# A change to a kernel

A Trainium2 kernel in raw Bass. Each change is traced through the code before it is run; then its result is given, and at the end why.

## The inputs

The reference program's inputs, by name, type and shape:

~~~text
x: float32 [8192, 64]
adj: int32 [8192, 8192]
L0_gnn_W: float32 [2, 64, 64]
L0_gnn_lin_w: float32 [2, 128, 32]
L0_gnn_lin_b: float32 [2, 32]
L0_gnn_attn: float32 [2, 32, 1]
L0_gnn_mlp_w: float32 [192, 64]
L0_gnn_mlp_b: float32 [64]
L1_gnn_weight: float32 [128, 64]
L1_gnn_bias: float32 [64]
~~~

## The kernel

This version passes the check below. Parts that the changes do not touch are left out, as marked.

~~~python
import concourse.bass as bass
from concourse import mybir
from contextlib import ExitStack
FP32 = mybir.dt.float32
BF16 = mybir.dt.bfloat16
FP16 = mybir.dt.float16
FP8 = mybir.dt.float8e3
U16 = mybir.dt.uint16
I32 = mybir.dt.int32
U32 = mybir.dt.uint32
U8 = mybir.dt.uint8
ALU = mybir.AluOpType
ACT = mybir.ActivationFunctionType
AX = mybir.AxisListType
RMAX = bass.bass_isa.ReduceOp.max
P = 128
N = 8192
C = 64
CE = C + 1
HID = 32
T = N // P
# ... lines 22 to 25 left out
NCH = N // CHJ
# ... lines 27 to 29 left out
IT = RG // P
NG = N // RG
NT = NG * NCH
PB = CHJ * RG // (4 * P)
LU = QC * NT
WC = 3 * CE
WF = 2 * CE
WO = WC
WR = WC + WF + 1
MC = 2 * C + 1
HC = 2 * C + 2
# ... lines 41 to 45 left out
WTOP = 512.0
YTOP = 4.0
# ... lines 48 to 54 stand in the diff
def w32(buf):
    return buf.bitcast(U32)
class Chain:
    def __init__(self, eng, sem):
        self.eng, self.sem, self.k = eng, sem, 0
    def step(self, ins):
        self.k += 1
        ins.then_inc(self.sem, 1)
        self.eng.wait_ge(self.sem, self.k)
    def mark(self, ins):
        self.k += 1
        ins.then_inc(self.sem, 1)
    def sync(self):
        self.eng.wait_ge(self.sem, self.k)
def gnn_program(nc, x, adj, w, lin_w, lin_b, attn, mlp_w, mlp_b, w1, bias1, out):
    ctx = ExitStack()
    with ctx:
        def sb(name, shape, dt):
            return ctx.enter_context(nc.sbuf_tensor(name, shape, dt))
        def sem(name):
            return ctx.enter_context(nc.semaphore(name))
# ... lines 76 to 82 stand in the diff
        hw = sb("hw", [P, T, CE], FP32)
        ub = [sb(f"ub{i}", [P, RG], FP32) for i in range(2)]
        parts = sb("parts", [P, IT * 5 * CE], FP32)
        av = sb("av", [P, IT, CE], FP32)
        bb = sb("bb", [P, IT, CE], FP32)
        att = sb("att", [P, IT, C], FP32)
        po = sb("po", [P, IT, CE], FP32)
# ... lines 90 to 97 left out
        expv = sb("expv", [P, T, 2], FP32)
# ... lines 99 to 112 left out
        wcat = sb("wcat", [P, 4 * HC], FP32)
# ... lines 114 to 124 left out
        mlpb = sb("mlpb", [P, C], FP32)
        b1b = sb("b1b", [P, C], FP32)
        region = sb("region", [P, 94 * KB], U8)
        bank = [ctx.enter_context(nc.psum_tensor(f"bank{i}", [P, 512], FP32)) for i in range(8)]
        def at(off, n, dt):
            return region[:, off:off + n].bitcast(dt)
# ... lines 131 to 142 stand in the diff
        cen, x2b = spare[0], spare[1:3]
        lin = parts[0:C, 0:128].rearrange("p (l k h) -> p l k h", l=2, k=2)
        linp = parts[0:C, 128:256].rearrange("p (l k h) -> p l k h", l=2, k=2)
        wtd = parts[0:C, 256:512].rearrange("p (l c) -> p l c", l=2)
        atb = parts[:, 512:576].rearrange("p (l h) -> p l h", l=2)
        lbb = parts[:, 576:640].rearrange("p (l h) -> p l h", l=2)
        lbp = parts[:, 640:704].rearrange("p (l h) -> p l h", l=2)
        scratch = wsplit[:, :, :].rearrange("p t c -> p (t c)")
        hn = scratch[:, 0:2 * T * C].bitcast(FP32).rearrange("p (t c) -> p t c", c=C)
        hcat0 = scratch[:, 2 * T * C:4 * T * C].bitcast(FP16).rearrange("p (t c) -> p t c", c=2 * C)
        ln0 = sm[:, :].rearrange("p (s t) -> p s t", t=T)
# ... lines 154 to 158 left out
        xg = [stg[i][:, :, 2:] for i in range(2)]
        woff = wsplit[:, :, :].bitcast(FP16)
        wf16 = wsplit[:, :, :].rearrange("p t c -> p (t c)")[:, 0:T * MC].bitcast(FP16).rearrange("p (t c) -> p t c", c=MC)
        acc_on = [bank[it // 2][:, (it % 2) * WC:(it % 2 + 1) * WC] for it in range(IT)]
        acc_off = [bank[4 + it // 3][:, (it % 3) * WF:(it % 3 + 1) * WF] for it in range(IT)]
        acc_m = [[bank[3 * h + it // 3][:, (it % 3) * MC:(it % 3 + 1) * MC] for it in range(IT)] for h in range(2)]
# ... lines 165 to 170 stand in the diff
        def grp(k):
            return slice(IT * k, IT * k + IT)
        def quarter(k):
            return slice(16 * k, 16 * k + 16)
        def dgrp(d, k):
            return d.rearrange("p (t c) -> p t c", c=C)[:, grp(k), :]
        def pairs(ap):
            return ap.rearrange("p (q b) c -> p q (b c)", b=2)
        def wide(v, n=C):
            return v.unsqueeze(2).to_broadcast([P, IT, n])
        def wide16(v):
            return v.unsqueeze(2).to_broadcast([P, 16, C])
# ... lines 183 to 203 stand in the diff
        on_out = [sem(f"on_sums_taken{l}") for l in range(2)]
        off_out = [sem(f"off_sums_taken{l}") for l in range(2)]
        adj_in = [sem(f"adj_loaded{i}") for i in range(NA)]
        c_st = [sem(f"codes_stored{i}") for i in range(NP)]
        coded, pairs_r, packed_r, tp_done, p_in = sem("coded"), sem("pairs_packed"), sem("packed"), sem("codes_transposed"), sem("codes_taken")
# ... lines 209 to 251 stand in the diff
                    if n == 0:
                        for i in range(NP):
                            sp.wait_ge(c_st[i], 16 * len(range(i, NT, NP)))
                    sp.dma_start(pt[M % NP], codes_d[n]).then_inc(c_in[M % NP], 16)
# ... lines 256 to 264 left out
            def _(pool):
# ... lines 266 to 273 left out
                pool.wait_ge(const, 5 + QC)
                nc.gpsimd.affine_select(out=identf[:, :], in_=identf[:, :], compare_op=ALU.not_equal, fill=1.0,
                                        base=0, pattern=[[-1, P]], channel_multiplier=1).then_inc(const, 1)
                pool.wait_ge(const, 6 + QC)
                nc.gpsimd.tensor_copy(identb[:, :], identf[:, :]).then_inc(const, 1)
                nc.gpsimd.tensor_copy(identh[:, :], identf[:, :]).then_inc(const, 1)
                def store_u(X):
                    l, k = X // NG, X % NG
# ... lines 282 to 288 stand in the diff
                    pool.dma_start(ub[G % 2][:, :], u_d[l, g * RG:(g + 1) * RG].partition_broadcast(P)).then_inc(ub_in[G % 2], 16)
                def load_h0(E):
                    pool.wait_ge(h0_st, 16 * 4)
# ... lines 292 to 310 stand in the diff
                for k in range(NG):
# ... lines 312 to 322 stand in the diff
                        load_u(e + 2)
# ... lines 324 to 326 left out
                    pool.dma_start(dgrp(m1_d, e), xg[X % 2]).then_inc(m_st[X % 2], 16)
# ... lines 328 to 331 left out
                    load_h0(e + 2)
# ... lines 333 to 350 stand in the diff
                        load_u(NG + e + 2)
# ... lines 352 to 366 left out
            def _(act):
# ... lines 368 to 380 left out
                def take_ht(X, tb):
# ... lines 382 to 384 left out
                    nc.scalar.activation(hT[X % 2][:, :], tb[:, :].bitcast(FP16), ACT.Copy, accum_out=hsum[:, X:X + 1]).then_inc(hT_r, 1)
                def products(X, r, pb):
                    nt = min(3, IT - 3 * r)
                    t0 = IT * (X % NG) + 3 * r
# ... lines 389 to 395 stand in the diff
                        act.wait_ge(m_st[X % 2], 16 * ((X - NG) // 2))
                    if r == 0:
                        act.wait_ge(w_on, NCH)
                        act.wait_ge(w_off, NCH)
                    nc.scalar.activation(hw[:, t0:t0 + nt, 0:C], pv[:, :, 0:C], ACT.Copy, scale=hq[:, 0, 1:2])
                    nc.scalar.activation(stg[X % 2][:, 3 * r:3 * r + nt, :], pv[:, :, C:HC], ACT.Copy, scale=hq[:, 0, 1:2]).then_inc(mm_out, 1)
# ... lines 402 to 405 left out
                def ramps(l, n, q):
                    U = LU * l + 4 * n + q
                    g, c = n // NCH, n % NCH
                    G = NG * l + g
# ... lines 410 to 417 stand in the diff
                        act.wait_ge(bv_r, 1)
                    if q == 0 and g == 0 and l == 1:
                        act.wait_ge(d_r, NG + c + 1)
                    sv = onb[U % NS].rearrange("k (i b) -> k b i", b=2)
                    for b in range(2):
                        t = c * TC + 2 * q + b
                        last = nc.scalar.activation(sv[:, b, :], ub[G % 2][:, :], ACT.Relu, bias=bigv[l][:, t:t + 1], scale=BIG)
                    last.then_inc(sgn, 1)
                def take_codes(n):
                    act.wait_ge(tp_done, n + 1)
                    if n >= NP:
                        act.wait_ge(off_r, 4 * (n - NP) + 4)
                        act.wait_ge(c_st[n % NP], 16 * (n // NP))
                    nc.scalar.activation(pt[n % NP].bitcast(U16), tpb[:, :].bitcast(U16), ACT.Copy).then_inc(p_in, 1)
                def store_codes(n):
                    act.wait_ge(p_in, n + 1)
                    act.dma_start(codes_d[n], pt[n % NP]).then_inc(c_st[n % NP], 16)
                def scaled_sums(e):
                    if e > 0:
                        act.wait_ge(red, e)
                    for it in range(IT):
# ... lines 439 to 441 left out
                        nc.scalar.activation(part5[:, it, 0:3, :], acc_on[it].rearrange("p (j c) -> p j c", c=CE), ACT.Copy,
                                             scale=rowf[:, t, 0:1]).then_inc(on_out[0], 1)
                    for it in range(IT):
                        if it % 3 == 0:
                            act.wait_ge(off_sum, 3 * e + it // 3 + 1)
                        t = IT * e + it
                        nc.scalar.activation(part5[:, it, 3:5, :], acc_off[it].rearrange("p (j c) -> p j c", c=CE), ACT.Copy,
                                             scale=rowf[:, t, 1:2]).then_inc(off_out[0], 1)
# ... lines 450 to 455 stand in the diff
                    high0(k)
                for k in range(NG + 1):
                    if k < NG:
                        take_ht(k, bank[6 + k % 2])
# ... lines 460 to 477 stand in the diff
                    if g > 1 and r < 2:
# ... lines 479 to 498 left out
                for n in range(1, NT):
# ... lines 500 to 505 stand in the diff
                for g in range(NG):
                    act.wait_ge(o_r, g + 1)
                    act.dma_start(out_v[g], pairs(fin[g % 2])).then_inc(o_st[g % 2], 16)
# ... lines 509 to 511 left out
            def _(dve):
                ec = Chain(dve, ech)
                bc = Chain(dve, bch)
                sc = Chain(dve, sch)
                lc = Chain(dve, lch)
                mc = Chain(dve, mch)
                wc = Chain(dve, wch)
                def norm_root(ch, var, y, t, hv):
# ... lines 520 to 526 left out
                    for i in range(3):
                        ch.sync()
                        ch.mark(nc.vector.tensor_tensor(t, y, y, ALU.mult))
                        ch.sync()
                        ch.mark(nc.vector.tensor_tensor(t, t, hv, ALU.mult))
                        ch.sync()
# ... lines 533 to 541 stand in the diff
                    lc.mark(nc.vector.tensor_reduce(ln0[:, 1, quarter(k)], hw[:, quarter(k), 0:C], AX.X, ALU.add))
                def normal(k):
                    lc.sync()
# ... lines 545 to 551 left out
                def low(X):
                    dve.wait_ge(hi_r, X - NG + 1)
                    nc.vector.scalar_tensor_tensor(hcat[X % 2][:, :, C:], hb[X % 2][:, :, :], hq[:, 0, 0:1], hcat[X % 2][:, :, 0:C],
                                                   ALU.mult, ALU.subtract).then_inc(cat_r, 1)
                def columns_0(k, r):
                    nt = min(3, IT - 3 * r)
                    t0 = IT * k + 3 * r
                    pv = bank[3 * (k % 2) + r][:, 0:nt * HC].rearrange("p (t c) -> p t c", c=HC)
# ... lines 560 to 567 stand in the diff
                def biased_0():
                    dve.wait_ge(u_r, 3 * NG)
                    nc.vector.tensor_scalar(bigv[0][:, :], vu[:, 0, :], cb[:, 0:1], BIG, ALU.add, ALU.mult).then_inc(bv_r, 1)
                def columns_out(X):
                    k = X % NG
                    s = stg[X % 2]
                    dve.wait_ge(mm_out, 3 * X + 3)
                    dve.wait_ge(u_st[X % 2], 16 * ((X - NG) // 2 + 4))
                    bc.sync()
                    nc.vector.tensor_copy(vu[:, :, grp(k)].rearrange("p s t -> p t s"), s[:, :, 0:2]).then_inc(u_r, 1)
                    bc.mark(nc.vector.tensor_scalar(bigv[1][:, grp(k)], s[:, :, 0], cb[:, 1:2], BIG, ALU.add, ALU.mult))
# ... lines 579 to 585 stand in the diff
                    wc.mark(nc.vector.tensor_reduce(cb[:, :], lbp, AX.X, ALU.add))
                    nc.vector.tensor_reduce(la[:, :, :], linp, AX.X, ALU.add).then_inc(la_s, 1)
                def w_turned():
                    dve.wait_ge(wt_p, 1)
# ... lines 590 to 595 stand in the diff
                    wc.sync()
                    dve.wait_ge(const, 8 + QC)
                    nc.vector.tensor_reduce(wmx[:, 0, 0:1], wcat[:, 0:NW], AX.X, ALU.max, apply_absolute_value=True).then_inc(wx_r, 1)
# ... lines 599 to 663 left out
                def split_first(l):
                    on, off = expv[:, 0:2, 0:1].to_broadcast([P, 2, CE]), expv[:, 0:2, 1:2].to_broadcast([P, 2, CE])
                    part = [wsplit[:, 0:2, j * CE:(j + 1) * CE] for j in range(3)]
                    hi, lo = woff[:, 0:2, WO:WO + CE], woff[:, 0:2, WO + CE:WO + WF]
                    full, rest, small = av[:, 0:2, :], bb[:, 0:2, :], po[:, 0:2, :]
# ... lines 669 to 683 left out
                    sc.sync()
                    sc.mark(nc.vector.tensor_tensor(rest, full, part[0], ALU.subtract))
                    nc.vector.tensor_tensor(lo, small, hi, ALU.subtract).then_inc(w_first, 1)
# ... lines 687 to 705 stand in the diff
                    on = w32(onb[U % NS])
                    nc.vector.scalar_tensor_tensor(on, on, word(BITS[q]), w32(pt[(NT * l + n) % NP]), ALU.bitwise_and,
                                                   ALU.bitwise_and).then_inc(on_r, 1)
                def off_mask(l, n, q):
# ... lines 710 to 715 stand in the diff
                def codes_in(n):
                    M = NT + n
                    dve.wait_ge(c_in[M % NP], 16 * (M // NP + 1 - len(range(M % NP, NT, NP))))
                def convert(n, h):
# ... lines 720 to 740 stand in the diff
                    bc.mark(nc.vector.tensor_reduce(hs[:, :], hsum[:, NG * l:NG * (l + 1)], AX.X, ALU.add))
                def h_spread(l):
                    bc.sync()
                    nc.vector.tensor_copy(hsb, hs[:, :].to_broadcast([P, P])).then_inc(hs_r, 1)
                def mean_out(l):
                    dve.wait_ge(mw_p, l + 1)
                    ec.sync()
                    nc.vector.tensor_scalar(meanw[:, 0:C], tpb[:, 0:C], hq[:, 0, 1:2] if l else winv, 1.0 / N, ALU.mult, ALU.mult).then_inc(mw_r, 1)
# ... lines 749 to 759 left out
                def sums_out(E):
# ... lines 761 to 768 left out
                    for i in range(3):
                        nt = min(3, IT - 3 * i)
# ... lines 771 to 838 left out
                for k in range(NG):
# ... lines 840 to 843 left out
                    if k == 1:
                        convert(0, 0)
                    if k == 2:
                        convert(0, 1)
# ... lines 848 to 876 stand in the diff
                    if g > 0 and r == 2:
# ... lines 878 to 882 left out
                    if n == 2:
# ... lines 884 to 890 stand in the diff
                        denominators(g - 1)
# ... lines 892 to 898 left out
                    if g > 0 and r == 2:
# ... lines 900 to 913 stand in the diff
                        exp_arg(g - 1)
                    if g > 1 and r == 2:
                        columns_out(NG + g - 2)
# ... lines 917 to 924 left out
                sums_out(e)
# ... lines 926 to 942 stand in the diff
                max_parts(1)
                max_row(2)
                max_out(2, hmx[:, 1, :])
# ... lines 946 to 958 stand in the diff
                    E = NG + e
                    dve.wait_ge(h_r, E + 1)
                    dve.wait_ge(tT, 2 * NG)
                    dve.wait_ge(g_tT, e) if e else None
# ... lines 963 to 1016 left out
                def y_and_base(e, half, pb):
                    pv = pb[:, :].rearrange("p (t s c) -> p t s c", s=2, c=C)
# ... lines 1019 to 1034 left out
                def split_y(c):
                    dve.wait_ge(q_out, 2 * c + 2)
                    lc.sync()
                    if c > 0:
                        dve.wait_ge(w_y, c)
                    mc.sync()
                    mc.step(nc.vector.tensor_tensor(yb, hw[:, grp(c), 0:C], wide(ymul[:, grp(c)]), ALU.mult))
                    mc.step(nc.vector.tensor_copy(wf16[:, grp(c), 0:C], yb))
                    nc.vector.tensor_tensor(wf16[:, grp(c), C:2 * C], yb, wf16[:, grp(c), 0:C], ALU.subtract).then_inc(w_y, 1)
                for n in range(NT):
# ... lines 1045 to 1054 stand in the diff
                        mean_out(1)
                    if g > 0:
# ... lines 1057 to 1096 left out
                    if g > 1 and r == 5:
                        low_3(g - 2)
# ... lines 1099 to 1106 stand in the diff
                        if r == 1:
# ... lines 1108 to 1253 left out
            def _(pe):
# ... lines 1255 to 1285 left out
                def transpose_codes(n):
                    pe.wait_ge(packed_r, n + 1)
                    if n > 0:
                        pe.wait_ge(p_in, n)
                    claim_b7()
                    src = packed.bitcast(BF16).rearrange("p (t k) -> p t k", t=IT)
                    for it in range(IT):
                        last = nc.tensor.transpose(tpb[:, :].bitcast(BF16)[:, it * P:(it + 1) * P], src[:, it, :], identb[:, :])
                    last.then_inc(tp_done, 1)
# ... lines 1295 to 1344 left out
                def last_units(l, n):
                    U = LU * l + 4 * n
# ... lines 1347 to 1354 left out
                    for it in range(IT):
# ... lines 1356 to 1360 left out
                        if it in (2, 5, 7):
                            last.then_inc(off_sum, 1)
                def spread_max(n, src):
# ... lines 1364 to 1370 stand in the diff
                last.then_inc(wt_p, 1)
# ... lines 1372 to 1379 left out
                for k in range(NG + 1):
# ... lines 1381 to 1386 left out
                    if k >= 1:
                        for r in range(3):
# ... lines 1389 to 1412 stand in the diff
                    if g > 0 and r == 5:
# ... lines 1414 to 1561 left out
~~~

## The check

Each version is built for the chip and then run in the instruction-level simulator with its race detector on. The run must end, and the outputs must be finite and agree with the reference within bounds. A version can fail by a data race, a semaphore race, a deadlock, NaN or inf, wrong values, a read of memory that it has not written, or a refusal by the build. The simulator fills memory that was never written with NaN and refuses most reads of bytes that still belong to an earlier tile.

## Change 1, to the kernel above

~~~diff
--- before.py
+++ after.py
@@ -48,7 +48,7 @@
 HTOP = 4096.0
 ROOT = 0x5F3759DF
 SPLIT_ON, SPLIT_OFF, SPLIT_Y = 5, 3, 3
-NA, NP, NS, NO = 3, 3, 8, 6
+NA, NP, NS, NO = 3, 4, 8, 6
 KB = 1024
 def word(bits):
     return bits * 0x01010101
@@ -76,7 +76,7 @@
         codes_d = nc.dram_tensor("codes_d", (NT, P, PB), U8).ap()
         u_d = nc.dram_tensor("u_d", (2, N), FP32).ap()
         h0_d = nc.dram_tensor("h0_d", (P, T * C), FP32).ap()
-        x0_d = nc.dram_tensor("x0_d", (P, T * C), FP32).ap()
+        m0_d = nc.dram_tensor("m0_d", (P, T * C), FP32).ap()
         m1_d = nc.dram_tensor("m1_d", (P, T * C), FP32).ap()
         base_d = nc.dram_tensor("base_d", (P, T * C), FP32).ap()
         wsplit = sb("wsplit", [P, T, WR], BF16)
@@ -131,12 +131,13 @@
         adjb = [at(16 * i * KB, 16 * KB, I32).rearrange("p (t j) -> p t j", j=CHJ) for i in range(NA)]
         code = at(48 * KB, 8 * KB, U8).rearrange("p (t j) -> p t j", j=CHJ)
         packed = at(56 * KB, 2 * KB, U8)
-        highp = at(58 * KB, 2 * KB, U8)
-        xb = [packed, highp]
-        pt = [at(60 * KB + 2 * i * KB, 2 * KB, U8) for i in range(NP)]
+        pt = [at(58 * KB + 2 * i * KB, 2 * KB, U8) for i in range(NP)]
         onb = [at(66 * KB + 2 * i * KB, 2 * KB, U8) for i in range(NS)]
         offb = [at(82 * KB + 2 * i * KB, 2 * KB, U8) for i in range(NO)]
-        xr = at(66 * KB, 16 * KB, FP32).rearrange("p (t c) -> p t c", c=C)
+        xq = [at(78 * KB + 4 * ((k + 1) % 4) * KB, 4 * KB, FP32).rearrange("p (t c) -> p t c", c=C) for k in range(4)]
+        m0 = [at(78 * KB + 2 * ((k + 2) % 8) * KB, 2 * KB, FP32).rearrange("p (t c) -> p t c", c=C) for k in range(NG)]
+        xi = [at(2 * i * KB, 2 * KB, FP32).rearrange("p (t c) -> p t c", c=C) for i in range(2)]
+        xb = [packed, at(4 * KB, 2 * KB, U8)]
         part5 = parts[:, :].rearrange("p (t j c) -> p t j c", j=5, c=CE)
         rsum = parts[:, 0:IT * 2 * CE].rearrange("p (t s c) -> p t s c", s=2, c=CE)
         spare = [parts[:, IT * 2 * CE + i * IT * C:IT * 2 * CE + (i + 1) * IT * C].rearrange("p (t c) -> p t c", c=C) for i in range(3)]
@@ -165,6 +166,7 @@
         tpb = bank[7]
         winv, ysc, yinv = wsc[:, 5:6], wsc[:, 6:7], wsc[:, 7:8]
         x_v = x.rearrange("(k q p b) c -> k p q (b c)", k=4, p=P, b=2)
+        xin_v = x.rearrange("(g q p b) c -> g p q (b c)", g=NG, p=P, b=2)
         out_v = out.rearrange("(g q p b) c -> g p q (b c)", g=NG, p=P, b=2)
         adj_v = adj.rearrange("(g h t p) j -> g h p t j", h=2, t=4, p=P)
         u_v = u_d.rearrange("l (g q p b) -> l g p q b", g=NG, p=P, b=2)
@@ -183,21 +185,22 @@
         MORDER = [(0, c) for c in range(6)] + [(1, c) for c in range(6)] + [(0, 6), (0, 7), (1, 6), (1, 7)] + \
                  [(g, c) for g in range(2, NG) for c in range(NCH)]
         x_in = [sem(f"x_loaded{k}") for k in range(4)]
-        wts, const = sem("weights_loaded"), sem("constants_made")
+        wts_a, wts, const = sem("attention_weights_loaded"), sem("weights_loaded"), sem("constants_made")
         wch, la_s, wt_p, wt_s, wa_p = sem("weight_chain"), sem("lin_attn_made"), sem("w_transposed"), sem("wt_copied"), sem("w_attn_product")
         wx_r, wqs, w_ready = sem("weight_max_parts"), sem("weight_scale_chain"), sem("weights_split")
         mx_t, mx_d, mx_b = sem("max_transposed"), sem("max_diagonal"), sem("max_spread")
         s_cen, s_sq, hn_r, hi0_r, cat0_r, h0_st = (sem("centred"), sem("squares"), sem("h0_ready"), sem("h0_high"), sem("h0_split"),
                                                    sem("h0_stored"))
         h_r, hi_r, cat_r = sem("h_ready"), sem("h_high"), sem("h_split")
-        x0_r, x0_st, m_st = sem("x0_ready"), sem("x0_stored"), [sem(f"m1_stored{i}") for i in range(2)]
+        m0_st, m_st = sem("m0_stored"), [sem(f"m1_stored{i}") for i in range(2)]
         tT, hT_r, mm_done, mm_out, mm_v, d_r = (sem("h_transposed"), sem("ht_ready"), sem("products"), sem("products_taken"),
                                                 sem("products_taken_by_vector"), sem("v_u_ready"))
         u_r, bv_r, w_first = sem("u_ready"), sem("v_scaled"), sem("first_tiles_split")
         u_st = [sem(f"u_stored{i}") for i in range(2)]
         ub_in = [sem(f"u_loaded{i}") for i in range(2)]
         vm, ea, eb, bch, scl = sem("max_parts"), sem("exp_args"), sem("exps"), sem("scale_chain"), sem("scaled")
-        w_on, w_off, sch, och, w_y = sem("on_side_split"), sem("off_side_split"), sem("split_chain"), sem("off_chain"), sem("y_split")
+        w_on, w_off, sch, w_y = sem("on_side_split"), sem("off_side_split"), sem("split_chain"), sem("y_split")
+        sp_a, sp_h, sp_b, sp_m = sem("split_scaled"), sem("split_high"), sem("split_rest"), sem("split_middle")
         hs_r, mw_p, mw_r = sem("h_sum"), sem("mean_product"), sem("mean_ready")
         sgn, on_r, off_r, on_done, off_done = sem("ramps"), sem("on_ready"), sem("off_ready"), sem("on_used"), sem("off_used")
         on_sum, off_sum = sem("on_sums_done"), sem("off_sums_done")
@@ -209,43 +212,42 @@
         c_in = [sem(f"codes_loaded{i}") for i in range(NP)]
         red, ech, mn_r, ex_r = sem("sums_added"), sem("row_chain"), sem("exp_arg"), sem("exp_done")
         hg_in = [sem(f"h0_loaded{i}") for i in range(2)]
-        xg_in = [sem(f"x0_m1_loaded{i}") for i in range(2)]
-        g_cat, g_tT, g_hT, g_mm, g_x2, xm_r = sem("h2_split"), sem("h2_transposed"), sem("h2t_ready"), sem("h2_product"), sem("x2_ready"), sem("x0_m1_added")
+        xg_in = [sem(f"m0_m1_loaded{i}") for i in range(2)]
+        xi_in = [sem(f"x_again_loaded{i}") for i in range(2)]
+        g_cat, g_tT, g_hT, g_mm, g_x2, xm_r = sem("h2_split"), sem("h2_transposed"), sem("h2t_ready"), sem("h2_product"), sem("x2_ready"), sem("x_m0_m1_added")
         q_cat, q_tT, q_hT, q_mm, q_out = sem("h3_split"), sem("h3_transposed"), sem("h3t_ready"), sem("h3_products"), sem("h3_products_taken")
         lch, base_r = sem("norm_chain"), sem("base_ready")
         base_st = [sem(f"base_stored{i}") for i in range(2)]
         mixed, eq, used, summed, taken, mch = sem("mixed"), sem("equal_one"), sem("eq_used"), sem("mean_sums_done"), sem("mean_sums_taken"), sem("mean_chain")
         bs_in = [sem(f"base_loaded{i}") for i in range(2)]
         o_r, o_st = sem("out_ready"), [sem(f"out_stored{i}") for i in range(2)]
-        NWT = 16 * 14
+        NWA, NWT = 16 * 6, 16 * 8
+        STORES = {3: (0,), 4: (1, 2), 5: (3,), 6: (4, 5, 6, 7)}
+        def nth(l, c):
+            return c if l == 0 else NCH - 2 + c
         def columns(buf, it, b):
             return buf.bitcast(FP8).rearrange("k (h p r b) -> k h r b p", h=IT // 2, r=2, b=2)[:, it // 2, it % 2, b, :]
         with nc.Block() as block:
             @block.sync
             def _(sp):
                 for k in range(4):
-                    sp.dma_start(pairs(xr[:, quarter(k), :]), x_v[k]).then_inc(x_in[k], 16)
+                    sp.dma_start(pairs(xq[k]), x_v[k]).then_inc(x_in[k], 16)
                 for hf in range(2):
-                    rows = slice(C * hf, C * (hf + 1))
-                    sp.dma_start(wcat[rows, 0:2 * HC].rearrange("c (l x) -> c l x", x=HC)[:, :, 0:C],
-                                 w.rearrange("l c o -> c l o")).then_inc(wts, 16)
-                    if hf == 0:
-                        for k in range(2):
-                            sp.dma_start(lin[:, :, k, :], lin_w[:, C * (1 - k):C * (2 - k), :].rearrange("l c h -> c l h")).then_inc(wts, 16)
-                        sp.dma_start(atb, attn.rearrange("l h o -> l (h o)").partition_broadcast(P)).then_inc(wts, 16)
-                        sp.dma_start(lbb, lin_b.partition_broadcast(P)).then_inc(wts, 16)
-                    sp.dma_start(wcat[rows, 0:3 * HC].rearrange("c (l x) -> c l x", x=HC)[:, :, C + 2:HC],
-                                 mlp_w.rearrange("(l c) o -> c l o", c=C)).then_inc(wts, 16)
-                    sp.dma_start(wcat[rows, 2 * HC:2 * HC + C], w1[0:C, :]).then_inc(wts, 16)
-                    sp.dma_start(wcat[rows, 3 * HC:3 * HC + C], w1[C:2 * C, :]).then_inc(wts, 16)
-                sp.dma_start(mlpb[:, :], mlp_b.partition_broadcast(P)).then_inc(wts, 16)
-                sp.dma_start(b1b[:, :], bias1.partition_broadcast(P)).then_inc(wts, 16)
+                    sp.dma_start(wcat[C * hf:C * (hf + 1), 0:2 * HC].rearrange("c (l x) -> c l x", x=HC)[:, :, 0:C],
+                                 w.rearrange("l c o -> c l o")).then_inc(wts_a, 16)
+                for k in range(2):
+                    sp.dma_start(lin[:, :, k, :], lin_w[:, C * (1 - k):C * (2 - k), :].rearrange("l c h -> c l h")).then_inc(wts_a, 16)
+                sp.dma_start(atb, attn.rearrange("l h o -> l (h o)").partition_broadcast(P)).then_inc(wts_a, 16)
+                sp.dma_start(lbb, lin_b.partition_broadcast(P)).then_inc(wts_a, 16)
                 for m in range(2 * NT):
                     n, h = m // 2, m % 2
                     g, c = n // NCH, n % NCH
                     if m >= NA:
                         sp.wait_ge(coded, m - NA + 1)
                     sp.dma_start(adjb[m % NA], adj_v[g, h, :, :, c * CHJ:(c + 1) * CHJ]).then_inc(adj_in[m % NA], 16)
+                    for k in STORES.get(m, ()):
+                        sp.wait_ge(mm_out, 3 * k + 3)
+                        sp.dma_start(dgrp(m0_d, k), m0[k]).then_inc(m0_st, 16)
                 for n in range(NT):
                     M = NT + n
                     sp.wait_ge(off_r, 4 * (M - NP) + 4)
@@ -282,7 +284,7 @@
                     pool.wait_ge(u_r, 3 * X + 3 if l == 0 else 2 * NG + X + 1)
                     pool.dma_start(u_v[l, k], vu[:, 1, grp(k)].rearrange("p (q b) -> p q b", b=2)).then_inc(u_st[X % 2], 16)
                 def load_u(G):
-                    pool.wait_ge(u_st[G % 2], 16 * (G // 2 + 1))
+                    pool.wait_ge(u_st[G % 2], 16 * 4 if 2 <= G < NG else 16 * (G // 2 + 1))
                     if G >= 2:
                         pool.wait_ge(sgn, 4 * NCH * (G - 1))
                     l, g = G // NG, G % NG
@@ -292,19 +294,6 @@
                     if E >= 2:
                         pool.wait_ge(h_r, E - 1)
                     pool.dma_start(hg[E % 2][:, :, :], dgrp(h0_d, E % NG)).then_inc(hg_in[E % 2], 16)
-                def split_off(l, c):
-                    ts = slice(2, IT) if c == 0 else grp(c)
-                    n = 6 if c == 0 else IT
-                    ch = offch
-                    pool.wait_ge(w_first, 2 * l + 2)
-                    if l == 1:
-                        pool.wait_ge(off_sum, 3 * NG)
-                    hi, lo = woff[:, ts, WO:WO + CE], woff[:, ts, WO + CE:WO + WF]
-                    ch.step(nc.gpsimd.tensor_tensor(po[:, 0:n, :], hw[:, ts, :], expv[:, ts, 1:2].to_broadcast([P, n, CE]), ALU.mult))
-                    ch.step(nc.gpsimd.tensor_copy(hi, po[:, 0:n, :]))
-                    nc.gpsimd.tensor_tensor(lo, po[:, 0:n, :], hi, ALU.subtract).then_inc(w_off, 1)
-                    pool.wait_ge(w_off, NCH * l + c + 1)
-                offch = Chain(pool, och)
                 for k in range(4):
                     pool.wait_ge(hn_r, k + 1)
                     pool.dma_start(h0_d.rearrange("p (t c) -> p t c", c=C)[:, quarter(k), :], hn[:, quarter(k), :]).then_inc(h0_st, 16)
@@ -312,11 +301,7 @@
                     store_u(k)
                     if k < 2:
                         load_u(k)
-                    pool.wait_ge(x0_r, 3 * k + 3)
-                    pool.dma_start(dgrp(x0_d, k), xr[:, grp(k), :]).then_inc(x0_st, 16)
                 load_h0(0)
-                for c in range(NCH):
-                    split_off(0, c)
                 load_h0(1)
                 for e in range(NG):
                     if e + 2 < NG:
@@ -333,18 +318,17 @@
                 def load_x(e):
                     if e == 0:
                         pool.wait_ge(d_r, 2 * NG)
-                        pool.wait_ge(x0_st, 16 * NG)
+                        pool.wait_ge(m0_st, 16 * NG)
                         for i in range(2):
                             pool.wait_ge(m_st[i], 16 * NG // 2)
                     else:
                         pool.wait_ge(xm_r, e)
-                    pool.dma_start(xg[0], dgrp(x0_d, e)).then_inc(xg_in[0], 16)
+                    pool.dma_start(pairs(xi[e % 2]), xin_v[e]).then_inc(xi_in[e % 2], 16)
+                    pool.dma_start(xg[0], dgrp(m0_d, e)).then_inc(xg_in[0], 16)
                     pool.dma_start(xg[1], dgrp(m1_d, e)).then_inc(xg_in[1], 16)
                 def store_base(e):
                     pool.wait_ge(base_r, e + 1)
                     pool.dma_start(dgrp(base_d, e), x2b[e % 2]).then_inc(base_st[e % 2], 16)
-                for c in range(NCH):
-                    split_off(1, c)
                 load_x(0)
                 for e in range(NG):
                     if e + 2 < NG:
@@ -389,7 +373,8 @@
                     pv = pb[:, 0:nt * HC].rearrange("p (t c) -> p t c", c=HC)
                     act.wait_ge(mm_done, 3 * X + r + 1)
                     if X < NG:
-                        nc.scalar.activation(hw[:, t0:t0 + nt, 0:C], pv[:, :, 0:C], ACT.Copy, scale=winv).then_inc(mm_out, 1)
+                        nc.scalar.activation(hw[:, t0:t0 + nt, 0:C], pv[:, :, 0:C], ACT.Copy, scale=winv)
+                        nc.scalar.activation(m0[X][:, 3 * r:3 * r + nt, :], pv[:, :, C + 2:], ACT.Copy, scale=winv).then_inc(mm_out, 1)
                         return
                     if X >= NG + 2 and r == 0:
                         act.wait_ge(d_r, X - 1)
@@ -410,8 +395,8 @@
                     if U >= NS:
                         act.wait_ge(on_done, U - NS + 1)
                         act.wait_ge(off_r, U - NS + 1)
-                    elif U == 0:
-                        act.wait_ge(x0_st, 16 * NG)
+                    elif U == NS - 2:
+                        act.wait_ge(m0_st, 16 * NG)
                     if q == 0 and c == 0:
                         act.wait_ge(ub_in[G % 2], 16 * (G // 2 + 1))
                     if q == 0 and g == 0 and l == 0:
@@ -450,6 +435,21 @@
                 def row_exp(E):
                     act.wait_ge(mn_r, E + 1)
                     nc.scalar.activation(ee, ee, ACT.Exp).then_inc(ex_r, 1)
+                def cast_high(l, c):
+                    act.wait_ge(sp_a, 2 * nth(l, c))
+                    nc.scalar.activation(wsplit[:, grp(c), 0:CE], av[:, :, :], ACT.Copy)
+                    nc.scalar.activation(woff[:, grp(c), WO:WO + CE], po[:, :, :], ACT.Copy).then_inc(sp_h, 1)
+                def cast_middle(l, c):
+                    act.wait_ge(sp_b, nth(l, c))
+                    nc.scalar.activation(wsplit[:, grp(c), CE:2 * CE], bb[:, :, :], ACT.Copy).then_inc(sp_m, 1)
+                for hf in range(2):
+                    rows = slice(C * hf, C * (hf + 1))
+                    act.dma_start(wcat[rows, 0:3 * HC].rearrange("c (l x) -> c l x", x=HC)[:, :, C + 2:HC],
+                                  mlp_w.rearrange("(l c) o -> c l o", c=C)).then_inc(wts, 16)
+                    act.dma_start(wcat[rows, 2 * HC:2 * HC + C], w1[0:C, :]).then_inc(wts, 16)
+                    act.dma_start(wcat[rows, 3 * HC:3 * HC + C], w1[C:2 * C, :]).then_inc(wts, 16)
+                act.dma_start(mlpb[:, :], mlp_b.partition_broadcast(P)).then_inc(wts, 16)
+                act.dma_start(b1b[:, :], bias1.partition_broadcast(P)).then_inc(wts, 16)
                 for k in range(4):
                     squares(k)
                 for k in range(4):
@@ -460,18 +460,24 @@
                     if k >= 1:
                         for r in range(3):
                             products(k - 1, r, bank[3 * ((k - 1) % 2) + r])
-                ramps(0, 0, 0)
+                take_codes(0)
+                store_codes(0)
                 exps(0)
                 for n in range(NT):
                     g, r = n // NCH, n % NCH
-                    if n > 0:
-                        ramps(0, n, 0)
+                    ramps(0, n, 0)
+                    if g == 0 and r > 0:
+                        cast_high(0, r)
                     ramps(0, n, 1)
-                    take_codes(n)
+                    if n + 1 < NT:
+                        take_codes(n + 1)
                     if r == 5 and g > 0:
                         high(NG + g - 1)
                     ramps(0, n, 2)
-                    store_codes(n)
+                    if n + 1 < NT:
+                        store_codes(n + 1)
+                    if g == 0 and r > 0:
+                        cast_middle(0, r)
                     ramps(0, n, 3)
                     if g > 0 and r == 7:
                         products(NG + g - 1, 0, tpb)
@@ -500,6 +506,10 @@
                     g, r = n // NCH, n % NCH
                     for q in range(QC):
                         ramps(1, n, q)
+                        if g == 0 and r > 1 and q == 0:
+                            cast_high(1, r)
+                        if g == 0 and r > 1 and q == 2:
+                            cast_middle(1, r)
                     if g > 0 and r == 4:
                         row_exp(NG + g - 1)
                 row_exp(2 * NG - 1)
@@ -533,9 +543,9 @@
                         ch.mark(nc.vector.scalar_tensor_tensor(y, t, 1.5, y, ALU.add, ALU.mult))
                 def centre(k):
                     dve.wait_ge(x_in[k], 16)
-                    lc.mark(nc.vector.tensor_reduce(ln0[:, 0, quarter(k)], xr[:, quarter(k), :], AX.X, ALU.add))
+                    lc.mark(nc.vector.tensor_reduce(ln0[:, 0, quarter(k)], xq[k], AX.X, ALU.add))
                     lc.sync()
-                    nc.vector.scalar_tensor_tensor(hn[:, quarter(k), :], xr[:, quarter(k), :], float(C), wide16(ln0[:, 0, quarter(k)]),
+                    nc.vector.scalar_tensor_tensor(hn[:, quarter(k), :], xq[k], float(C), wide16(ln0[:, 0, quarter(k)]),
                                                    ALU.mult, ALU.subtract).then_inc(s_cen, 1)
                 def variance(k):
                     dve.wait_ge(s_sq, k + 1)
@@ -560,8 +570,6 @@
                     dve.wait_ge(mm_out, 3 * k + r + 1)
                     nc.vector.tensor_scalar(vu[:, :, t0:t0 + nt].rearrange("p s t -> p t s"), pv[:, :, C:C + 2], winv, None,
                                             ALU.mult).then_inc(u_r, 1)
-                    nc.vector.scalar_tensor_tensor(xr[:, t0:t0 + nt, :], pv[:, :, C + 2:], winv, xr[:, t0:t0 + nt, :],
-                                                   ALU.mult, ALU.add).then_inc(x0_r, 1)
                 def largest_0(k):
                     dve.wait_ge(mm_out, 3 * k + 3)
                     nc.vector.tensor_reduce(pmx[:, 1, k:k + 1], hw[:, grp(k), 0:C], AX.XY, ALU.max, apply_absolute_value=True).then_inc(d_r, 1)
@@ -579,7 +587,7 @@
                     bc.sync()
                     nc.vector.tensor_reduce(pmx[:, 1, k:k + 1], hw[:, grp(k), 0:C], AX.XY, ALU.max, apply_absolute_value=True).then_inc(d_r, 1)
                 def attention_vectors():
-                    dve.wait_ge(wts, NWT)
+                    dve.wait_ge(wts_a, NWA)
                     wc.mark(nc.vector.tensor_tensor(lbp, lbb, atb, ALU.mult))
                     wc.mark(nc.vector.tensor_tensor(linp, lin, atb[0:C, :, :].unsqueeze(2).to_broadcast([C, 2, 2, HID]), ALU.mult))
                     wc.sync()
@@ -590,6 +598,7 @@
                     nc.vector.tensor_copy(wtd, bank[0][0:C, 0:2 * P].rearrange("p (l c) -> p l c", l=2)).then_inc(wt_s, 1)
                 def weight_parts():
                     dve.wait_ge(wa_p, 1)
+                    dve.wait_ge(wts, NWT)
                     wc.sync()
                     wc.mark(nc.vector.tensor_copy(wcat[:, 0:2 * HC].rearrange("c (l x) -> c l x", x=HC)[:, :, C:C + 2],
                                                   bank[1][:, 0:4].rearrange("p (l k) -> p l k", k=2)))
@@ -687,19 +696,41 @@
                     sc.sync()
                     sc.step(nc.vector.tensor_copy(part[1], rest))
                     nc.vector.tensor_tensor(part[2], rest, part[1], ALU.subtract).then_inc(w_first, 1)
-                def split_on(l, c):
+                def split(l, c):
                     ts, n = (slice(2, IT), IT - 2) if c == 0 else (grp(c), IT)
                     part = [wsplit[:, ts, j * CE:(j + 1) * CE] for j in range(3)]
-                    full, rest = av[:, 0:n, :], bb[:, 0:n, :]
+                    hi, lo = woff[:, ts, WO:WO + CE], woff[:, ts, WO + CE:WO + WF]
+                    full, rest, small = av[:, 0:n, :], bb[:, 0:n, :], po[:, 0:n, :]
                     if c == 0:
                         dve.wait_ge(w_first, 2 * l + 2)
                     else:
                         dve.wait_ge(w_on, NCH * l + c)
-                    sc.step(nc.vector.tensor_tensor(full, hw[:, ts, :], expv[:, ts, 0:1].to_broadcast([P, n, CE]), ALU.mult))
-                    sc.step(nc.vector.tensor_copy(part[0], full))
-                    sc.step(nc.vector.tensor_tensor(rest, full, part[0], ALU.subtract))
+                        dve.wait_ge(w_off, NCH * l + c)
+                    sc.mark(nc.vector.tensor_tensor(full, hw[:, ts, :], expv[:, ts, 0:1].to_broadcast([P, n, CE]), ALU.mult))
+                    sc.mark(nc.vector.tensor_tensor(small, hw[:, ts, :], expv[:, ts, 1:2].to_broadcast([P, n, CE]), ALU.mult))
+                    sc.sync()
+                    sc.mark(nc.vector.tensor_copy(part[0], full))
+                    sc.mark(nc.vector.tensor_copy(hi, small))
+                    sc.sync()
+                    sc.mark(nc.vector.tensor_tensor(rest, full, part[0], ALU.subtract))
+                    nc.vector.tensor_tensor(lo, small, hi, ALU.subtract).then_inc(w_off, 1)
+                    sc.sync()
                     sc.step(nc.vector.tensor_copy(part[1], rest))
                     nc.vector.tensor_tensor(part[2], rest, part[1], ALU.subtract).then_inc(w_on, 1)
+                def split_scaled(l, c):
+                    dve.wait_ge(w_on, NCH * l + c)
+                    dve.wait_ge(w_off, NCH * l + c)
+                    nc.vector.tensor_tensor(av[:, :, :], hw[:, grp(c), :], expv[:, grp(c), 0:1].to_broadcast([P, IT, CE]), ALU.mult).then_inc(sp_a, 1)
+                    nc.vector.tensor_tensor(po[:, :, :], hw[:, grp(c), :], expv[:, grp(c), 1:2].to_broadcast([P, IT, CE]), ALU.mult).then_inc(sp_a, 1)
+                def split_rest(l, c):
+                    dve.wait_ge(sp_h, nth(l, c))
+                    nc.vector.tensor_tensor(bb[:, :, :], av[:, :, :], wsplit[:, grp(c), 0:CE], ALU.subtract).then_inc(sp_b, 1)
+                    nc.vector.tensor_tensor(woff[:, grp(c), WO + CE:WO + WF], po[:, :, :], woff[:, grp(c), WO:WO + CE],
+                                            ALU.subtract).then_inc(w_off, 1)
+                def split_last(l, c):
+                    dve.wait_ge(sp_m, nth(l, c))
+                    nc.vector.tensor_tensor(wsplit[:, grp(c), 2 * CE:WC], bb[:, :, :], wsplit[:, grp(c), CE:2 * CE],
+                                            ALU.subtract).then_inc(w_on, 1)
                 def on_mask(l, n, q):
                     U = LU * l + 4 * n + q
                     dve.wait_ge(sgn, U + 1)
@@ -710,6 +741,8 @@
                     U = LU * l + 4 * n + q
                     if U >= NO:
                         dve.wait_ge(off_done, U - NO + 1)
+                    elif U == 0:
+                        dve.wait_ge(m0_st, 16 * NG)
                     dve.wait_ge(on_r, U + 1)
                     nc.vector.scalar_tensor_tensor(w32(offb[U % NO]), w32(pt[(NT * l + n) % NP]), word(BITS[q]), w32(onb[U % NS]),
                                                    ALU.bitwise_and, ALU.bitwise_xor).then_inc(off_r, 1)
@@ -720,21 +753,20 @@
                     m = 2 * n + h
                     dve.wait_ge(adj_in[m % NA], 16 * (m // NA + 1))
                     if n > 0:
-                        dve.wait_ge(pairs_r, 2 * n)
+                        dve.wait_ge(packed_r, n)
                     nc.vector.tensor_scalar(code[:, 4 * h:4 * h + 4, :], adjb[m % NA], 1.375, 3.0, ALU.mult, ALU.min).then_inc(coded, 1)
                 cq = [code[:, :, 256 * q:256 * (q + 1)].bitcast(U32) for q in range(QC)]
                 pk = w32(packed).rearrange("p (t k) -> p t k", t=IT)
-                hp = w32(highp).rearrange("p (t k) -> p t k", t=IT)
                 def pack_pairs(n):
                     dve.wait_ge(coded, 2 * n + 2)
                     if n > 0:
                         dve.wait_ge(tp_done, n)
                         dve.wait_ge(packed_r, n)
                     nc.vector.scalar_tensor_tensor(pk, cq[1], 2, cq[0], ALU.logical_shift_left, ALU.bitwise_or).then_inc(pairs_r, 1)
-                    nc.vector.scalar_tensor_tensor(hp, cq[3], 2, cq[2], ALU.logical_shift_left, ALU.bitwise_or).then_inc(pairs_r, 1)
+                    nc.vector.scalar_tensor_tensor(cq[2], cq[3], 2, cq[2], ALU.logical_shift_left, ALU.bitwise_or).then_inc(pairs_r, 1)
                 def pack(n):
                     dve.wait_ge(pairs_r, 2 * n + 2)
-                    nc.vector.scalar_tensor_tensor(pk, hp, 4, pk, ALU.logical_shift_left, ALU.bitwise_or).then_inc(packed_r, 1)
+                    nc.vector.scalar_tensor_tensor(pk, cq[2], 4, pk, ALU.logical_shift_left, ALU.bitwise_or).then_inc(packed_r, 1)
                 def h_sums(l):
                     dve.wait_ge(hT_r, NG * (l + 1))
                     bc.sync()
@@ -848,29 +880,38 @@
                         pack_pairs(0)
                     if k == 3:
                         pack(0)
+                    if k == 4:
+                        convert(1, 0)
                     if k == 5:
-                        convert(1, 0)
+                        convert(1, 1)
                 biased_0()
                 largest_0(NG - 1)
                 max_parts(0)
-                convert(1, 1)
                 max_row(1)
                 pack_pairs(1)
                 max_out(1, hmx[:, 1, :])
                 scales(0)
                 pack(1)
+                convert(2, 0)
                 scales_end(0)
                 split_first(0)
-                split_on(0, 0)
+                split(0, 0)
+                convert(2, 1)
+                pack_pairs(2)
+                pack(2)
                 for n in range(NT):
                     g, r = n // NCH, n % NCH
-                    ahead = n + 2 < NT
+                    ahead = n + 3 < NT
                     dve.wait_ge(p_in, n + 1)
+                    if n + 1 < NCH:
+                        split_scaled(0, n + 1)
                     on_mask(0, n, 0)
                     on_mask(0, n, 1)
                     off_mask(0, n, 0)
+                    if n + 1 < NCH:
+                        split_rest(0, n + 1)
                     if ahead:
-                        convert(n + 2, 0)
+                        convert(n + 3, 0)
                     off_mask(0, n, 1)
                     if g > 0 and r == 1:
                         add_pairs(g - 1)
@@ -884,7 +925,7 @@
                         mean_out(0)
                     on_mask(0, n, 2)
                     if ahead:
-                        convert(n + 2, 1)
+                        convert(n + 3, 1)
                     if g > 0 and r == 1:
                         add_third(g - 1)
                     if g > 0 and r == 2:
@@ -900,14 +941,14 @@
                         attend(g - 1)
                     on_mask(0, n, 3)
                     if ahead:
-                        pack_pairs(n + 2)
+                        pack_pairs(n + 3)
                     if g > 0 and r == 1:
                         lonely(g - 1)
                     off_mask(0, n, 3)
                     if ahead:
-                        pack(n + 2)
-                    if g == 0 and r + 1 < NCH:
-                        split_on(0, r + 1)
+                        pack(n + 3)
+                    if n + 1 < NCH:
+                        split_last(0, n + 1)
                     if g > 0 and r == 1:
                         lonely_mean(g - 1)
                     if g > 0 and r == 2:
@@ -926,17 +967,17 @@
                 row_scales(e)
                 lonely_add(e)
                 lonely(e)
-                columns_out(NG + e - 1)
                 lonely_mean(e)
                 lonely_add(e)
                 denominators(e)
                 attend(e)
                 exp_arg(e)
-                on_mask(1, 0, 2)
+                columns_out(NG + e - 1)
                 elu(e)
                 residual(e)
+                on_mask(1, 0, 2)
+                low(NG + e)
                 off_mask(1, 0, 2)
-                low(NG + e)
                 on_mask(1, 0, 3)
                 off_mask(1, 0, 3)
                 columns_out(NG + e)
@@ -946,13 +987,16 @@
                 scales(1)
                 scales_end(1)
                 split_first(1)
-                split_on(1, 0)
+                split(1, 0)
                 def old_x(e):
                     for i in range(2):
                         dve.wait_ge(xg_in[i], 16 * (e + 1))
                     if e >= 2:
                         dve.wait_ge(base_st[e % 2], 16 * (e // 2))
                     lc.mark(nc.vector.tensor_tensor(x2b[e % 2], xg[0], xg[1], ALU.add))
+                    dve.wait_ge(xi_in[e % 2], 16 * (e // 2 + 1))
+                    lc.sync()
+                    lc.mark(nc.vector.tensor_tensor(x2b[e % 2], x2b[e % 2], xi[e % 2], ALU.add))
                     lc.sync()
                     nc.vector.tensor_tensor(x2b[e % 2], x2b[e % 2], mlpb[:, :].unsqueeze(1).to_broadcast([P, IT, C]), ALU.add).then_inc(xm_r, 1)
                 def high_2(e):
@@ -1045,10 +1089,14 @@
                     g, r = n // NCH, n % NCH
                     if n > 0:
                         codes_in(n)
+                        if n + 1 < NCH:
+                            split_scaled(1, n + 1)
                         on_mask(1, n, 0)
                         on_mask(1, n, 1)
                         off_mask(1, n, 0)
                         off_mask(1, n, 1)
+                        if n + 1 < NCH:
+                            split_rest(1, n + 1)
                     if n == 1:
                         h_sums(1)
                     if n == 2:
@@ -1099,8 +1147,10 @@
                     if n > 0:
                         off_mask(1, n, 2)
                         off_mask(1, n, 3)
-                    if g == 0 and r + 1 < NCH:
-                        split_on(1, r + 1)
+                    if n == 0:
+                        split(1, 1)
+                    elif n + 1 < NCH:
+                        split_last(1, n + 1)
                     if g > 0:
                         if r == 0:
                             row_scales(NG + g - 1)
@@ -1364,7 +1414,7 @@
                     nc.tensor.transpose(bank[3][0:2, 0:P], src, identf[:, :]).then_inc(mx_t, 1)
                     pe.wait_ge(mx_d, n + 1)
                     nc.tensor.matmul(bank[3][:, P:P + 2], ones2[:, :], diag[:, :], start=True, stop=True).then_inc(mx_b, 1)
-                pe.wait_ge(wts, NWT)
+                pe.wait_ge(wts_a, NWA)
                 pe.wait_ge(const, 6 + QC)
                 for l in range(2):
                     last = nc.tensor.transpose(bank[0][0:C, P * l:P * (l + 1)], wcat[:, HC * l:HC * l + C], identf[:, :])
@@ -1389,24 +1439,22 @@
                             if k >= 3:
                                 pe.wait_ge(mm_out, 3 * (k - 3) + r + 1)
                                 pe.wait_ge(u_r, 3 * (k - 3) + r + 1)
-                                pe.wait_ge(x0_r, 3 * (k - 3) + r + 1)
                             multiply_h(k - 1, r, bank[3 * ((k - 1) % 2) + r])
                 b7.append((hT_r, NG))
                 pe.wait_ge(mm_out, 3 * NG)
                 pe.wait_ge(u_r, 3 * NG)
-                pe.wait_ge(x0_r, 3 * NG)
                 transpose_codes(0)
                 pe.wait_ge(vm, 2)
                 spread_max(1, hmx[:, 0, :])
+                transpose_codes(1)
                 for n in range(NT):
                     g, r = n // NCH, n % NCH
-                    if n + 1 < NT:
-                        transpose_codes(n + 1)
+                    if n + 2 < NT:
+                        transpose_codes(n + 2)
                     unit(0, n, 0)
                     unit(0, n, 1)
                     if n == 1 or (g > 0 and r >= 5) or (g > 1 and r == 0):
-                        if n + 1 < NT:
-                            pe.wait_ge(p_in, n + 2)
+                        pe.wait_ge(p_in, min(n + 3, NT))
                         claim_b7()
                     if n == 1:
                         mean_product(0)
~~~

### Trace

1. The hunks in order.
 - NP goes from 3 to 4. x0_d becomes m0_d.
 - Region map: highp goes and pt starts at 58K. xq, m0 and xi are new, and xb[1] sits at 4K. xin_v is new.
 - Semaphores: wts_a, m0_st, sp_a/h/b/m and xi_in come; x0_r, x0_st and och go. NWA, STORES and nth are new; NWT goes from 16 * 14 to 16 * 8.
 - SP: x goes to xq, only the attention weights load here, and m0 is stored between adjacency loads.
 - Pool: load_u threshold changes; split_off and the x0 stores go; load_x also loads xi.
 - ACT: m0 copy in products, ramp wait at U == 6, cast_high and cast_middle, weight DMAs, codes taken one chunk earlier.
 - DVE: xq reads, x0 sum gone, wts wait moved, split in three pieces, off_mask wait, packing in place, codes three ahead, tail reordered, old_x adds xi.
 - PE: wts_a, x0_r waits gone, transpose_codes two ahead, p_in threshold n + 3.

2. Region bytes. pt[0..3] = 58–66K, onb = 66–82K, offb = 82–94K, so the end is still 94K. xq[0..3] start at 82, 86, 90 and 78K, 4K each (16*64*4). m0[0..7] start at 82, 84, 86, 88, 90, 92, 78 and 80K, so m0[2k] and m0[2k+1] lie on xq[k]. Can ACT write m0 before DVE has read xq? ACT's squares wait on s_cen for each quarter, raised by the last reader of xq[k], and ACT runs squares before products. Closed.

3. Masks over m0. offb[0..5] covers m0[0..5]; `elif U == 0: dve.wait_ge(m0_st, 16 * NG)` guards the first write, and later ones follow on DVE. onb[6] and onb[7] cover m0[6] and m0[7]; ACT waits at U == NS - 2 = 6, and U = 7 follows. onb[0..5] (66–78K) now carries no x. STORES holds 1+2+1+4 = 8 stores, so m0_st ends at 128 = 16*8. Every wait is for the full total.

4. Can SP stall the kernel there? Load m=3 needs coded 1, then mm_out 3; m=4 needs coded 2, then mm_out 6 and 9; m=5 coded 3, mm_out 12; m=6 coded 4, mm_out 24. The four converts before these are (0,0), (0,1), (1,0) and (1,1), using m=0..3, and m=3 is loaded before the first store wait. mm_out up to 24 comes from ACT and PE, which do not wait for SP stores before it. No cycle.

5. mm_out now rides on the m0 copy, after the hw copy. ACT is strict FIFO by the Trainium skill's ScalarE queue statement, so mm_out covers both. columns_0 reads the bank only after mm_out, and PE reuses it after mm_out and u_r, so dropping x0_r leaves no unguarded PSUM reader.

6. Weights. wts_a: 2 + 2 + 1 + 1 = 6 DMAs = 96. wts: 3*2 + 2 = 8 DMAs = 128. PE reads only columns HC*l..HC*l+C first, which are wts_a data. The rest of wcat is read after weight_parts, where `dve.wait_ge(wts, NWT)` stands before wmx. mlpb is read by the same engine later.

7. Packing in place. cq[2] = cq[3]<<2 | cq[2] is elementwise on one address. pack(n) reads it after pairs_r 2n+2, and convert now waits packed_r n, so the next convert cannot overwrite cq[2] early. convert(n+3) needs pack(n+2), done in trip n-1; before the loop, pack(0), (1) and (2) each precede the next-chunk converts. pack_pairs(2) needs tp_done 2: PE runs transpose_codes(1) after spread_max, needing packed_r 2 and p_in 1, both earlier.

8. Code pipeline. ACT at n takes codes n+1, transposed at PE n-1. PE at r == 6 waits p_in n+3, that is take_codes(n+2) at ACT n+1, q1. Could products at ACT r == 7 block it? They come after q3 of that trip, later than the take. At n = 61..63 the threshold is min(n+3,64) = 64, met at ACT 62. take_codes(n+1) at slot (n+1)%4 waits off_r and c_st for four chunks back. Layer 1, M = 65: 16*(16+1-16) = 16, right. Closed.

9. Split handshake, layer 0. DVE n=0: split_scaled(0,1) gives sp_a 2; split_rest waits sp_h 1 from ACT n=1 after ramp U=4 (<8, no slot wait). split_last waits sp_m 1 from ACT n=1 after U=6 and take_codes(2), which needs PE transpose 2 at PE n=0, with packed_r 3 set before the loop. In general cast_middle for n+1 follows U = 4n+6, needing on_done and off_r 4n-1, units of trip n-1. Acyclic. n=2: mean_out needs PE's mean product, which waits p_in 4 at ACT n=2; cast_high(0,3) follows U=12, needing unit (0,1,0), issued before the mean product. Closed.

10. Layer 1. split(1,0) and split(1,1) raise w_on and w_off to 10, and n=1 starts split_scaled(1,2). nth(1,2) = 8 follows the seven of layer 0, so sp_a 16, sp_h 8 and sp_b 8 agree; c=7 gives 13. ACT casts from r = 2. split_rest(1,2) needs U=264, on_done 257, unit (1,0,0). Old split_off waited off_sum 24 before overwriting woff; is that lost? DVE reaches split_first(1) only after sums_out of the last group, which itself waits for off_sum. av, bb and po stay live across a trip; the printed work inside trips with g == 0 does not name them. Left-out lines there are not visible.

11. Late x. xi[0], xi[1] and xb[1] lie in adjb[0]. load_x(0) waits d_r 16, raised by DVE after every convert, and each convert had waited for its adjacency load. load_x(e) waits xm_r e, so xi[e%2] has been read. xi_in 16*(e//2+1) matches. xin_v with q of 4 gives tile 8g+2q+b, the x_v order. m0+m1+x+mlpb is the earlier sum.

12. Remaining. load_u waits 64 for G 2..7; all four stores per parity precede it. load_h0(1) now goes out earlier; hg's placement is left out and load_h0(0) already stands at that point. In the tail, columns_out(NG+e-1) still precedes on_mask(1,0,2); low(NG+e) needs only high after residual; neither waits on the moved masks.

13. The riskiest access is off_mask and ramps writing over m0, closed by the two m0_st waits; next is the DVE–ACT split, closed by the counts in steps 9 and 10. No fault follows from the printed lines, so the forecast is a pass, with small doubt over hidden aliases.

Verdict before the run: it passes the check (chance of passing: 80 in 100).

### Result

The version passed the check. It also gave the right result on a Trainium2 chip.

## Why change 1 passed

A near version failed with a semaphore race:

~~~text
SemaphoreRace: Pool (I-642) waits for semaphore $139 u_stored0 >= 32, which can be met by Pool (I-626) (incremented it to 32) and also by Pool (I-634) (incremented it to 64): on hardware the wait may pass after either.
~~~

From that version to this one:

~~~diff
--- before.py
+++ after.py
@@ -285,5 +285,5 @@
                     pool.dma_start(u_v[l, k], vu[:, 1, grp(k)].rearrange("p (q b) -> p q b", b=2)).then_inc(u_st[X % 2], 16)
                 def load_u(G):
-                    pool.wait_ge(u_st[G % 2], 16 * (G // 2 + 1))
+                    pool.wait_ge(u_st[G % 2], 16 * 4 if 2 <= G < NG else 16 * (G // 2 + 1))
                     if G >= 2:
                         pool.wait_ge(sgn, 4 * NCH * (G - 1))
~~~

The version holds because `load_u` now waits for a total: `16 * 4 if 2 <= G < NG`. In layer 0 the stores for k = 0, 2, 4, 6 raise `u_st[0]` to 16, 32, 48, 64, and all are issued before `load_u(2)`. Only all four together reach 64.

The near version waited for 32 at that place. The message says it can be met by I-626 (to 32) and I-634 (to 64), likely `store_u(2)` and `store_u(6)`. The rule comes from the message; the Trainium skill's DMA page states the same for several DMAs in flight on one semaphore: a lower count does not tell which data landed.

The old wait passed in the kernel before the change, likely through removed lines. Pool ran `split_off(0, c)`, which waits for `w_first`. That split needs `exps(0)`, which ACT issued after `ramps(0, 0, 0)` and its wait `act.wait_ge(x0_st, 16 * NG)`. The x0 stores followed the u stores on Pool's queue. The change removes `split_off` and the x0 stores. That the checker used this chain is not run.

The layer-0 loads for G = 0 and 1 keep 16, where only one store per semaphore has yet been issued.

The trace in hindsight. The forecast was right. Step 12 touched the deciding line ("load_u waits 64 for G 2..7; all four stores per parity precede it") and so excluded a deadlock, but it did not ask why 32 no longer served once `split_off` and the x0 stores left Pool. Steps 3, 4, 8, 9 and 10 recount correctly: 128 for `m0_st`, 24 for `mm_out`, 16 for M = 65, `sp_a` 16, U = 264. Step 2 rests on the body of `squares`, and step 10 on that of `sums_out` and on unlisted uses of `av`, `bb` and `po`; both are left out. The pass and the right result on the chip settle those doubts, and the `hg` doubt of step 12, for this version.

To carry over. When a change removes stores or waits from a queue, recheck each remaining wait for a partial count on a semaphore that several DMAs in flight raise: either something else orders the later increments, or the wait must ask for the full total.
